# A change to a kernel

A Trainium2 kernel in raw Bass. Each change is traced through the code before it is run; then its result is given, and at the end why.

## The inputs

The reference program's inputs, by name, type and shape:

~~~text
L0_attn_hidden_states: float32 [2, 1024, 256]
L0_attn_Wx: float32 [128, 256]
L0_attn_bx: float32 [128]
L0_attn_Wz: float32 [512, 256]
L0_attn_bz: float32 [512]
L0_attn_conv_w: float32 [512, 1, 4]
L0_attn_conv_b: float32 [512]
L0_attn_WB: float32 [128, 256]
L0_attn_WC: float32 [512, 256]
L0_attn_Wdt_down: float32 [128, 256]
L0_attn_Wdt: float32 [512, 128]
L0_attn_bdt: float32 [512]
L0_attn_A_log: float32 [512, 16]
L0_attn_D: float32 [512]
L0_attn_Wout: float32 [256, 512]
L0_attn_bout: float32 [256]
L0_ffn_gate_kernel: float32 [256, 8]
L0_ffn_w0_kernel: float32 [8, 256, 512]
L0_ffn_w1_kernel: float32 [8, 256, 512]
L0_ffn_wo_kernel: float32 [8, 512, 256]
L0_c: float32 [2, 256]
L0_wmod: float32 [256, 1536]
~~~

## The kernel

This version passes the check below. Parts that the changes do not touch are left out, as marked.

~~~python
from contextlib import ExitStack
import numpy as np
import concourse.bass as bass
from concourse import mybir
F32 = mybir.dt.float32
BF16 = mybir.dt.bfloat16
U32 = mybir.dt.uint32
I32 = mybir.dt.int32
ALU = mybir.AluOpType
ACT = mybir.ActivationFunctionType
AX = mybir.AxisListType
P = 128
NB = 2
L = 1024
DM = 256
DIN = 512
# ... lines 17 to 19 left out
NE = 8
MLP = 512
T = NB * L
NT = T // P
NTB = L // P
KD = DM // P
CH = DIN // P
HF = 512
BLK = P // DS
NG = NB * CH
# ... lines 30 to 35 left out
RC = 4
NS = (2 * T - NE) // P + NE
EPS = 1e-5
XW = DM + 5
BX, CB, BDT, DD, BZ, CW, AL = 0, CH, 2 * CH, 3 * CH, 4 * CH, 5 * CH, 5 * CH + CH * DC
# ... lines 41 to 48 stand in the diff
        def sb(name, shape, dt=F32):
# ... lines 50 to 56 stand in the diff
        PS = ctx.enter_context(nc.psum_tensor("PS", [P, 8, HF], F32))
        x_tok = sb("x_tok", [P, NT, DM])
        hT = sb("hT", [P, KD, T])
        uT = sb("uT", [P, NB * CH, L])
        col = sb("col", [P, NCOL])
# ... lines 62 to 66 left out
        ident = sb("ident", [P, P])
        iota8 = sb("iota8", [P, NE])
        iota_s = sb("iota_s", [P, NS])
        tri_f = sb("tri_f", [P, P])
        zrow = sb("zrow", [P, ZS * XW])
        since = sb("since", [P, 1])
        Dcol = sb("Dcol", [P, NB * CH])
        modc = sb("modc", [P, 6 * KD, NB])
        grow = sb("grow", [P, NB, 4, DM])
        row = sb("row", [P, DM])
# ... lines 77 to 85 stand in the diff
        btab = sb("btab", [P, NS])
        ptab = sb("ptab", [P, NS], U32)
        nhalf = sb("nhalf", [P, NT])
        stat = sb("stat", [P, NT, 6])
# ... lines 90 to 96 stand in the diff
            def take(n, dt=F32):
                words = n if dt is not BF16 else n // 2
                a = area[:, at[0]:at[0] + words]
                at[0] += words
                assert at[0] <= size, at[0]
                return a if dt is F32 else a.bitcast(dt)
            return take
        take = carve(Y, NB * CH * L)
# ... lines 105 to 116 left out
        take = carve(pool, POOL)
# ... lines 118 to 130 left out
        szT = Y[:, :].rearrange("p (g n) -> p g n", n=L)
        take = carve(pool, POOL)
# ... lines 133 to 135 left out
        du = take(2 * L).rearrange("p (r n) -> p r n", r=2)
        dbu = take(2 * L).rearrange("p (r n) -> p r n", r=2)
        hst = take(2 * L).rearrange("p (r n) -> p r n", r=2)
        prod = take(RC * L).rearrange("p (r n) -> p r n", r=RC)
        crep = hT[:, :, :].rearrange("p k n -> p (k n)").rearrange("p (r n) -> p r n", r=RC)
# ... lines 141 to 169 stand in the diff
        xgT = take(2 * KD * P).rearrange("p (r k n) -> p r k n", r=2, k=KD)
        sil = take(2 * MLP).rearrange("p (r n) -> p r n", r=2)
        inter = take(2 * MLP).rearrange("p (r n) -> p r n", r=2)
        intT = take(2 * MLP).rearrange("p (r k n) -> p r k n", r=2, k=KM)
        yo = take(2 * DM).rearrange("p (r n) -> p r n", r=2)
        gsel = take(2 * DM).rearrange("p (r n) -> p r n", r=2)
        x_in, small_in, w_in, sels_in = sem("x_in"), sem("small_in"), sem("w_in"), sem("sels_in")
        silu_c, c_wide, mod_mm, mod_step = sem("silu_c"), sem("c_wide"), sem("mod_mm"), sem("mod_step")
# ... lines 178 to 185 left out
        sp_abs, sp_exp, sp_w, sp_ln, sp_k, sp_sub, sp_min = (
            sem(n) for n in ("sp_abs", "sp_exp", "sp_w", "sp_ln", "sp_k", "sp_sub", "sp_min"))
        dt_free, delta_done, du_done = sem("dt_free"), sem("delta_done"), sem("du_done")
        B_hi, B_rest, B_mid, B_lo = (sem(n) for n in ("B_hi", "B_rest", "B_mid", "B_lo"))
        B_out, C_out = sem("B_out"), [sem("C_out0"), sem("C_out1")]
        a_over, b_over, c_over, passed = sem("a_over"), sem("b_over"), sem("c_over"), sem("passed")
        sel_done, stk_free = sem("sel_done"), sem("stk_free")
        stk_in, crep_in = [sem("stk_in0"), sem("stk_in1")], [sem(f"crep_in{h}") for h in range(RC)]
# ... lines 194 to 204 stand in the diff
        x2_out, noted, meta_done, gsel_done, yo_free, added = (sem(n) for n in ("x2_out", "noted", "meta_done", "gsel_done", "yo_free", "added"))
# ... lines 206 to 212 stand in the diff
        @block.sync
        def _(sp):
            sp.dma_start(x_tok[:, :, :], x_dram).then_inc(x_in, 16)
            sp.dma_start(cT_sb, cT.rearrange("(k p) n -> p k n", p=P)).then_inc(small_in, 16)
            sp.dma_start(wmod_sb, wmod.rearrange("(k p) n -> p k n", p=P)).then_inc(small_in, 16)
            sp.dma_start(ident[:, :], consts[:, 0:P]).then_inc(small_in, 16)
            sp.dma_start(iota8[:, :], consts[:, CI8:CI8 + NE]).then_inc(small_in, 16)
# ... lines 220 to 229 left out
            for dst, src in ((wdd_sb, wdd), (wB_sb, wB), (wC_sb, wC), (wz_sb[:, :, :], wz),
                             (wout_sb[:, :, :], wout), (gate_sb[:, :, :], gate)):
                sp.dma_start(dst, src.rearrange("(k p) n -> p k n", p=P)).then_inc(w_in, 16)
            sp.dma_start(wdt_sb, wdt).then_inc(w_in, 16)
            sp.dma_start(row[:, :], rows).then_inc(w_in, 16)
            sp.wait_ge(acol_turned, 1)
            sp.dma_start(A_dram.rearrange("(n k) s -> n (k s)", k=BLK), aturn).then_inc(acol_out, 16)
            sp.dma_start(state_rows[0:PARTS * 32, :], sels.rearrange("p (j m) -> p j m", j=4)[:, :, 0:BLK]).then_inc(sels_in, 16)
# ... lines 238 to 246 stand in the diff
            sp.sem_inc(B_out, 16)
            sp.wait_ge(mod_step, 9)
            with sp.Fori(0, NB) as b:
                def C_to_dram(c):
                    sp.wait_ge(C_copied, b * CH + (c + 2))
                    sp.dma_start(C_dram[bass.ds(b * DIN + c * P, P), :], C_st[:, c % 2, :]).then_inc(C_out[c % 2], 16)
# ... lines 253 to 261 left out
                sp.dma_start(B_dram[bass.ds(b * DXB, P), :, :], B_parts).then_inc(B_out, 16)
                for c in range(CH):
# ... lines 264 to 271 stand in the diff
                             B_dram[bass.ds((g2 * 2 + r) * 32, 32), :, :].rearrange("i a n -> a i n")).then_inc(stk_in[r], 16)
            def C_of(g2, last):
                for r in range(2):
                    for k in range(DS):
                        sp.wait_ge(prod_done, g2 * (2 * DS) + (r * DS + k + 1))
# ... lines 277 to 282 stand in the diff
            B_of(0, 0)
            with sp.Fori(0, NG // 2 - 1) as g2:
                C_of(g2, False)
            C_of(NG // 2 - 1, True)
            sp.wait_ge(b_over, 4)
# ... lines 288 to 313 stand in the diff
            pe.transpose(PS[0:DIN // BLK, 7, 0:P], col[:, AL:NCOL], ident[:, :]).then_inc(acol_mm, 1)
# ... lines 315 to 445 left out
            with pe.Fori(0, NG // 2 - 1) as g2:
                blocks_of(g2, False)
# ... lines 448 to 476 stand in the diff
                pe.wait_ge(xT_done, s2 * 2 + (r + 1))
                for k in range(KD):
                    m = pe.transpose(PS[:, 0, P * k:P * k + P], xg[:, r, P * k:P * k + P], ident[:, :])
# ... lines 480 to 497 left out
            def outward(s2, r):
# ... lines 499 to 501 left out
                for k in range(KM):
# ... lines 503 to 509 stand in the diff
            pe.sem_inc(inter_done, 2)
            pe.sem_inc(iT_done, 1)
            pe.sem_inc(yo_done, 2)
# ... lines 513 to 531 left out
        def _(act):
# ... lines 533 to 615 left out
            def skip(g2, r):
                chunk = uT[:, bass.ds(g2 * 2 + r, 1), :]
# ... lines 618 to 627 left out
            with act.Fori(1, NG // 2) as g2:
                decays_of(g2, False)
# ... lines 630 to 643 stand in the diff
                act.wait_ge(h01_mm, s2 * 2 + (r + 1))
                act.activation(xgT[:, r], PS[:, 0, 0:DM].rearrange("p (k n) -> p k n", k=KD),
                               ACT.Copy).then_inc(xT_done, 1)
            def silu_h(s2, r):
# ... lines 648 to 654 stand in the diff
            silu_h(0, 0)
            with act.Fori(0, SPAIRS) as s2:
# ... lines 657 to 663 left out
        def _(dve):
# ... lines 665 to 712 left out
            with dve.Fori(0, NB) as b:
                for j in range(2):
                    dve.wait_ge(turned, b * 2 + (j + 1))
                    for t in range(4):
                        at = b * NTB + (4 * j + t)
# ... lines 718 to 720 left out
            with dve.Fori(0, NB) as b:
# ... lines 722 to 728 left out
                def delta_of(c):
# ... lines 730 to 735 left out
                    chunk = delta[:, bass.ds(b * CH + c, 1), :]
# ... lines 737 to 762 left out
                delta_of(2)
# ... lines 764 to 769 stand in the diff
                n = r * DS + k
# ... lines 771 to 774 left out
                dve.tensor_tensor(dbu[:, k % 2, :], pair(4), du[:, r, :], ALU.mult).then_inc(dbu_done, 1)
            def scan(g2, r, k):
# ... lines 777 to 780 left out
                dve.tensor_tensor_scan(hst[:, k % 2, :], pair(2 * (k % 2)), dbu[:, k % 2, :], 0.0,
                                       ALU.mult, ALU.add).then_inc(scan_done, 1)
            with dve.Fori(0, NG // 2) as g2:
                for r in range(2):
# ... lines 785 to 787 left out
                        scan(g2, r, k - 1)
# ... lines 789 to 916 stand in the diff
                dve.wait_ge(h01_mm, s2 * 2 + (r + 3))
                dve.wait_ge(iT_mm, s2 * 2 + (r + 1))
                dve.tensor_tensor(inter[:, r, :], sil[:, r, :], PS[:, 3 + 2 * r, :], ALU.mult).then_inc(inter_done, 1)
            def take_inter(s2, r):
                dve.wait_ge(iT_mm, s2 * 2 + (r + 3))
                dve.wait_ge(oe_mm, s2 * 2 + (r + 1))
                dve.tensor_copy(intT[:, r].rearrange("p k n -> p (k n)"), PS[:, 1, :]).then_inc(iT_done, 1)
            def noted_of(s2, r):
                slot = bass.ds(s2 * 2 + r, 1)
# ... lines 926 to 932 left out
            def leave(s2, r):
                slot = bass.ds(s2 * 2 + r, 1)
                dve.wait_ge(meta_done, s2 * 8 + 4 * (r + 1))
                dve.wait_ge(yo_done, s2 * 2 + (r + 1))
                dve.scalar_tensor_tensor(gsel[:, r, :], grow[:, 1, 1, :], btab[:, slot], grow[:, 0, 1, :],
                                         ALU.mult, ALU.add).then_inc(gsel_done, 1)
                dve.wait_ge(gsel_done, s2 * 2 + (r + 1))
                dve.wait_ge(oe_mm, s2 * 2 + (r + 3))
# ... lines 941 to 949 stand in the diff
            noted_of(0, 1)
            gate_h(0, 0)
            with dve.Fori(0, SPAIRS) as s2:
# ... lines 953 to 967 left out
        def _(gp):
# ... lines 969 to 976 left out
            def times_u(g2, r):
                gp.tensor_tensor(du[:, r:r + 1, :], delta[:, bass.ds(g2 * 2 + r, 1), :], uT[:, bass.ds(g2 * 2 + r, 1), :],
                                 ALU.mult).then_inc(du_done, 1)
            def weigh(g2, r, k):
                n = r * DS + k
                gp.wait_ge(scan_done, g2 * (2 * DS) + (n + 3))
# ... lines 983 to 1022 stand in the diff
                gp.wait_ge(yo_done, 2 + slot + 1)
                if slot:
                    gp.wait_ge(added, 16 * slot)
                    gp.sem_inc(yo_free, 1)
                gp.indirect_dma_start(out=out, out_offset=bass.IndirectOffsetOnAxis(ap=ptab[:, slot:slot + 1], axis=0),
                                      in_=yo[:, slot % 2, :], in_offset=None, bounds_check=T - 1, oob_is_err=False,
                                      compute_op=ALU.add).then_inc(added, 16)
            gp.wait_ge(added, 16 * NS)
def kernel(**inputs):
# ... lines 1032 to 1036 left out
    at = {k.replace("attn_", ""): v for k, v in a.items()}
# ... lines 1038 to 1066 left out
    for name, v in arrays.items():
        v = _np.ascontiguousarray(v)
        feeds[f"in_{name}"] = v
        args.append(nc.dram_tensor(f"in_{name}", v.shape, _mybir.dt.from_np(v.dtype), kind="ExternalInput").ap())
    args.append(nc.dram_tensor("out", (T, DM), _mybir.dt.float32, kind="ExternalOutput").ap())
# ... lines 1072 to 1074 left out
~~~

## The check

Each version is built for the chip and then run in the instruction-level simulator with its race detector on. The run must end, and the outputs must be finite and agree with the reference within bounds. A version can fail by a data race, a semaphore race, a deadlock, NaN or inf, wrong values, a read of memory that it has not written, or a refusal by the build. The simulator fills memory that was never written with NaN and refuses most reads of bytes that still belong to an earlier tile.

## Change 1, to the kernel above

~~~diff
--- before.py
+++ after.py
@@ -41,8 +41,12 @@
 NCOL = AL + DIN // BLK
 CI8, CIS, CYW, CTRI = P, P + NE, P + NE + NS, P + NE + NS + 2 * P - BLK
 SPAIRS = (NS - 3) // 2
-ZS = 3
-assert NS % 2 and NS % ZS == 0
+XR = NE * T + 8 * P
+ZS = 4
+NZ = XR // (ZS * P)
+NQ = 4
+TQ = NT // NQ
+assert NS % 2 and XR % (ZS * P) == 0 and NZ >= NG * 4
 def adaln_mamba_moe(nc, x, cols, rows, consts, sels, cT, wmod, wx, wz, wB, wC, wdd, wdt, wout, gate, w0, w1, wo, out):
     ctx = ExitStack()
     with ctx:
@@ -50,7 +54,7 @@
             return ctx.enter_context(nc.sbuf_tensor(name, shape, dt))
         def sem(name):
             return ctx.enter_context(nc.semaphore(name))
-        xs_dram = nc.dram_tensor("expert_in_scratch", (NS * P, XW), F32, kind="Internal").ap()
+        xs_dram = nc.dram_tensor("expert_in_scratch", (XR, XW), F32, kind="Internal").ap()
         B_dram = nc.dram_tensor("B_parts_scratch", (NB * DXB, PARTS, L), BF16, kind="Internal").ap()
         A_dram = nc.dram_tensor("A_scratch", (DIN, DS), F32, kind="Internal").ap()
         C_dram = nc.dram_tensor("C_scratch", (NB * DIN, L), F32, kind="Internal").ap()
@@ -77,9 +81,11 @@
         gate_sb = sb("gate_sb", [P, KD, NE])
         wz_sb = sb("wz_sb", [P, KD, DIN])
         wout_sb = sb("wout_sb", [P, CH, DM])
+        wout0 = sb("wout0", [P, CH, DM])
         w12 = sb("w12", [P, 4, NT])
         posu = sb("posu", [P, 2, NT], U32)
         etab = sb("etab", [P, NS], I32)
+        rtab = sb("rtab", [P, NS], I32)
         ef = sb("ef", [P, NS])
         wsel = sb("wsel", [P, NS])
         wtab = sb("wtab", [P, NS])
@@ -90,7 +96,7 @@
         mv = sb("mv", [P, NT, 2])
         rstd = sb("rstd", [P, NT])
         Y = sb("Y", [P, NB * CH * L])
-        POOL = 20 * 1024
+        POOL = 2 * NE * KD * MLP + NT * XW
         pool = sb("pool", [P, POOL])
         def carve(area, size):
             at = [0]
@@ -141,29 +147,31 @@
         take = carve(pool, POOL)
         w0_sb = take(NE * KD * MLP).rearrange("p (e k n) -> p e k n", e=NE, k=KD)
         w1_sb = take(NE * KD * MLP).rearrange("p (e k n) -> p e k n", e=NE, k=KD)
-        v_st = take(2 * DIN).rearrange("p (r k n) -> p r k n", r=2, k=CH)
-        x2n = take(2 * DM).rearrange("p (r n) -> p r n", r=2)
-        x2m = take(2 * DM).rearrange("p (r n) -> p r n", r=2)
+        h2row = take(NT * XW).rearrange("p (t n) -> p t n", t=NT)
+        take = carve(hT[:, :, :].rearrange("p k n -> p (k n)"), KD * T)
+        x2n = take(TQ * DM).rearrange("p (r n) -> p r n", r=TQ)
         h2s = take(2 * KD * P).rearrange("p (r k n) -> p r k n", r=2, k=KD)
         top8 = take(NT * 8).rearrange("p (t n) -> p t n", t=NT)
-        idxf = take(NT * 8).rearrange("p (t n) -> p t n", t=NT)
         i8 = take(NT * 8, U32).rearrange("p (t n) -> p t n", t=NT)
+        idx2 = take(NT * 2).rearrange("p (q i t) -> p q i t", q=NQ, i=2)
         lgt = take(NT * NE).rearrange("p (t n) -> p t n", t=NT)
-        oh = take(2 * NT * NE).rearrange("p (r t n) -> p r t n", r=2, t=NT)
-        take = carve(Y, NB * CH * L)
-        ohs = take(NT * NE, BF16)
+        oh = take(2 * NT * NE).rearrange("p (q i t n) -> p q i t n", q=NQ, i=2, t=TQ)
+        ohp = take(2 * NT * NE).rearrange("p (q i t n) -> p q i t n", q=NQ, i=2, t=TQ)
+        ohs = take(NT * NE, BF16).rearrange("p (t n) -> p t n", t=NT)
+        sums = take(NQ * NE, BF16).rearrange("p (q n) -> p q n", q=NQ)
+        gsum = take(NQ * NE).rearrange("p (q n) -> p q n", q=NQ)
         tri = take(P, BF16)
         ones = take(P, BF16)
-        tots = take(NT * NE).rearrange("p (t n) -> p t n", t=NT)
-        pre = take((NT + 1) * NE).rearrange("p (t n) -> p t n", t=NT + 1)
+        onef = take(NE)
+        e_rows = take(NE)
+        place = take(NT * NE).rearrange("p (t n) -> p t n", t=NT)
+        posf = take(2 * NT).rearrange("p (q i t) -> p q i t", q=NQ, i=2)
         cnt = take(NE)
         cnti = take(NE, I32)
-        off = take(NE + 1)
-        offr = take(NE)
-        place = take(NT * NE).rearrange("p (t n) -> p t n", t=NT)
-        ohp = take(2 * NT * NE).rearrange("p (r t n) -> p r t n", r=2, t=NT)
-        posf = take(2 * NT).rearrange("p (r t) -> p r t", r=2)
-        h2row = uT[:, :, :].rearrange("p c n -> p (c n)")[:, 0:NT * XW].rearrange("p (t n) -> p t n", t=NT)
+        off = take(NE)
+        fall = take(NE)
+        reach = take((NE - 1) * NS).rearrange("p (j s) -> p j s", s=NS)
+        rf = take(NS)
         wo_sb = Y[:, :].rearrange("p (e k n) -> p e k n", e=NE, k=KM)
         take = carve(uT[:, :, :].rearrange("p c n -> p (c n)"), NB * CH * L)
         xg = take(2 * XW).rearrange("p (r n) -> p r n", r=2)
@@ -194,11 +202,13 @@
         brep_mm, exp_done, dbu_done, ud_done = sem("brep_mm"), sem("exp_done"), sem("dbu_done"), sem("ud_done")
         scan_done, prod_done, ysum_done, yev_done = sem("scan_done"), sem("prod_done"), sem("ysum_done"), sem("yev_done")
         d_done, zero_rows, xs_zeroed, z_mm, sz_done = (sem(n) for n in ("d_done", "zero_rows", "xs_zeroed", "z_mm", "sz_done"))
-        v_done, o_mm, x2_step, aggr2_done, rstd2_done = (
-            sem(n) for n in ("v_done", "o_mm", "x2_step", "aggr2_done", "rstd2_done"))
-        m_step, kept, h2_mm, h2_done, g_mm = (sem(n) for n in ("m_step", "kept", "h2_mm", "h2_done", "g_mm"))
-        route_step, count_mm, ex_done, max_done, index_done = (
-            sem(n) for n in ("route_step", "count_mm", "ex_done", "max_done", "index_done"))
+        folded, gated, bout_done = (sem(n) for n in ("folded", "gated", "bout_done"))
+        regated = sem("regated")
+        o_mm, x2_step, stat2_done, aggr2_done, rstd2_done, centred = (
+            sem(n) for n in ("o_mm", "x2_step", "stat2_done", "aggr2_done", "rstd2_done", "centred"))
+        h2_rows, h2_mm, h2_done, g_mm = (sem(n) for n in ("h2_rows", "h2_mm", "h2_done", "g_mm"))
+        route_step, gap_done, ex_done, max_done, index_done, picked, rank_mm, rank_read, count_mm = (
+            sem(n) for n in ("route_step", "gap_done", "ex_done", "max_done", "index_done", "picked", "rank_mm", "rank_read", "count_mm"))
         w01_in, wo_in, sent, xg_in = sem("w01_in"), sem("wo_in"), sem("sent"), [sem("xg_in0"), sem("xg_in1")]
         xT_mm, xT_done, h0_mm, h01_mm, sil_done, inter_done = (sem(n) for n in ("xT_mm", "xT_done", "h0_mm", "h01_mm", "sil_done", "inter_done"))
         iT_mm, iT_done, oe_mm, yo_done = (sem(n) for n in ("iT_mm", "iT_done", "oe_mm", "yo_done"))
@@ -206,7 +216,6 @@
         placed = sem("placed")
         def pair(bank):
             return PS[:, bank:bank + 2, :].rearrange("p a n -> p (a n)")
-        ROUTE = dict(gap=5, picked=8, weights=14)
         x_dram = x.rearrange("(t p) n -> p t n", p=P)
         out_dram = out.rearrange("(t p) n -> p t n", p=P)
         block = ctx.enter_context(nc.Block())
@@ -238,9 +247,6 @@
             sp.wait_ge(zero_rows, 4)
             sp.wait_ge(acol_out, 16)
             sp.dma_start(acol[:, :, :], A_dram.rearrange("(c p) s -> p c s", p=P)).then_inc(acol_in, 16)
-            for i in range(NS // ZS):
-                sp.dma_start(xs_dram[ZS * P * i:ZS * P * i + ZS * P, :].rearrange("(n p) c -> p n c", p=P),
-                             zrow[:, :].rearrange("p (n c) -> p n c", c=XW)).then_inc(xs_zeroed, 16)
             for r in range(2):
                 sp.sem_inc(C_out[r], 16)
                 sp.sem_inc(taps_in[r], 16)
@@ -264,8 +270,14 @@
                     C_to_dram(c)
             for landed, n in [(B_out, NB)] + [(o, NB * CH // 2) for o in C_out]:
                 sp.wait_ge(landed, 16 * (1 + n))
+            def zeros(i):
+                sp.dma_start(xs_dram[bass.ds(i * (ZS * P), ZS * P), :].rearrange("(n p) c -> p n c", p=P),
+                             zrow[:, :].rearrange("p (n c) -> p n c", c=XW)).then_inc(xs_zeroed, 16)
             sp.wait_ge(a_over, 4)
             sp.sem_inc(stk_free, 1)
+            sp.wait_ge(zero_rows, 4)
+            for i in range(NG * 4, NZ):
+                zeros(i)
             sp.sem_inc(prod_done, RC)
             def B_of(g2, r):
                 sp.dma_start(stk[0:PARTS * 32, r, :],
@@ -277,6 +289,8 @@
                         sp.dma_start(crep[:, k % RC, :],
                                      C_dram.rearrange("(h s) n -> h s n", s=DS)[bass.ds((g2 * 2 + r) * HC, HC), k, :]
                                      .unsqueeze(1).broadcast_to([HC, DS, L])).then_inc(crep_in[k % RC], 16)
+                        if k % 4 == 2:
+                            zeros((g2 * 2 + r) * 4 + k // 4)
                         if k == DS // 2 and not (last and r == 1):
                             sp.wait_ge(stk_free, g2 * 2 + (r + 1))
                             B_of(g2 + r, 1 - r)
@@ -288,26 +302,30 @@
             for dst, src in ((w0_sb, w0), (w1_sb, w1)):
                 for e in range(NE):
                     sp.dma_start(dst[:, e], src[e].rearrange("(k p) n -> p k n", p=P)).then_inc(w01_in, 16)
-            sp.wait_ge(x2_step, 4 * NT)
-            for t in range(4):
-                sp.dma_start(out_dram[:, 4 * t:4 * t + 4, :], x_tok[:, 4 * t:4 * t + 4, :]).then_inc(x2_out, 16)
-            sp.wait_ge(c_over, 4)
+            for q in range(NQ):
+                tiles = slice(TQ * q, TQ * q + TQ)
+                sp.wait_ge(x2_step, TQ * q + TQ)
+                sp.dma_start(out_dram[:, tiles, :], x_tok[:, tiles, :]).then_inc(x2_out, 16)
+            sp.wait_ge(c_over, 3)
             for e in range(NE):
                 sp.dma_start(wo_sb[:, e], wo[e].rearrange("(k p) n -> p k n", p=P)).then_inc(wo_in, 16)
             sp.wait_ge(sent, 16 * 2 * NT)
-            def rows_in(slot, r):
-                sp.dma_start(xg[:, r, :], xs_dram[bass.ds(slot * P, P), :]).then_inc(xg_in[r], 16)
-            rows_in(0, 0)
-            rows_in(1, 1)
+            def row_of(slot):
+                return sp.value_load(rtab[0:1, bass.ds(slot, 1)], min_val=0, max_val=XR - P)
+            def rows_in(first, r):
+                sp.dma_start(xg[:, r, :], xs_dram[bass.ds(first, P), :]).then_inc(xg_in[r], 16)
+            rows_in(row_of(0), 0)
+            rows_in(row_of(1), 1)
             with sp.Fori(0, SPAIRS) as s2:
                 for r in range(2):
+                    first = row_of(s2 * 2 + (r + 2))
                     sp.wait_ge(xT_mm, s2 * 2 + (r + 1))
                     sp.sem_inc(passed, 1)
                     sp.wait_ge(meta_done, s2 * 8 + 4 * (r + 1))
-                    rows_in(s2 * 2 + (r + 2), r)
+                    rows_in(first, r)
             sp.wait_ge(xT_mm, NS - 2)
             sp.wait_ge(meta_done, 4 * (NS - 2))
-            rows_in(NS - 1, 0)
+            rows_in(row_of(NS - 1), 0)
         @block.tensor
         def _(pe):
             pe.wait_ge(small_in, 16 * 7)
@@ -448,29 +466,59 @@
             blocks_of(NG // 2 - 1, True)
             pe.drain().then_inc(b_over, 1)
             pe.wait_ge(b_over, 4)
-            with pe.Fori(0, NT // 2) as t:
-                for j in range(2):
-                    pe.wait_ge(v_done, t * 2 + (j + 1))
-                    for k in range(CH):
-                        m = pe.matmul(PS[:, j, 0:DM], v_st[:, j, k, :], wout_sb[:, k, :], start=k == 0, stop=k == CH - 1)
-                    m.then_inc(o_mm, 1)
-            pe.sem_inc(h2_done, 2)
-            with pe.Fori(0, NT // 2) as t:
-                for j in range(2):
-                    pe.wait_ge(m_step, t * 4 + (2 * j + 2))
-                    pe.wait_ge(h2_done, t * 2 + (j + 1))
-                    for k in range(KD):
-                        m = pe.transpose(PS[:, 2 + j, P * k:P * k + P], x2m[:, j, P * k:P * k + P], ident[:, :])
-                    m.then_inc(h2_mm, 1)
-                for j in range(2):
-                    pe.wait_ge(h2_done, t * 2 + (j + 3))
-                    for k in range(KD):
-                        m = pe.matmul(PS[:, 4, bass.ds(t * (2 * NE) + j * NE, NE)], h2s[:, j, k, :], gate_sb[:, k, :],
-                                      start=k == 0, stop=k == KD - 1)
-                    m.then_inc(g_mm, 1)
-            pe.wait_ge(route_step, ROUTE["picked"])
-            pe.matmul(PS[:, 6, 0:NT * NE], tri, ohs, start=True, stop=True)
-            pe.matmul(PS[:, 7, 0:NT * NE], ones, ohs, start=True, stop=True).then_inc(count_mm, 1)
+            pe.wait_ge(folded, 2)
+            def outward_y(t):
+                b, at = t // NTB, t % NTB * P
+                if t == NTB:
+                    pe.wait_ge(gated, CH * NB)
+                if t >= 4:
+                    pe.wait_ge(x2_step, t - 3)
+                for k in range(CH):
+                    m = pe.matmul(PS[:, t % 4, 0:DM], uT[:, b * CH + k, at:at + P], (wout0, wout_sb)[b][:, k, :],
+                                  start=k == 0, stop=k == CH - 1)
+                m.then_inc(o_mm, 1)
+            def turn_h2(t):
+                pe.wait_ge(h2_rows, t + 1)
+                if t >= 2:
+                    pe.wait_ge(h2_done, t - 1)
+                for k in range(KD):
+                    m = pe.transpose(PS[:, 4 + t % 2, P * k:P * k + P], h2row[:, t, P * k:P * k + P], ident[:, :])
+                m.then_inc(h2_mm, 1)
+            def logits(t):
+                q, i = t // TQ, t % TQ
+                pe.wait_ge(h2_done, t + 1)
+                if q >= 2 and i == 0:
+                    pe.wait_ge(rank_read, q - 1)
+                for k in range(KD):
+                    m = pe.matmul(PS[:, 6 + q % 2, NE * i:NE * i + NE], h2s[:, t % 2, k, :], gate_sb[:, k, :],
+                                  start=k == 0, stop=k == KD - 1)
+                m.then_inc(g_mm, 1)
+            def ranks(q):
+                pe.wait_ge(picked, q + 1)
+                for i in range(TQ + (q == NQ - 1)):
+                    to = PS[:, 6 + q % 2, P + NE * i:P + NE * i + NE]
+                    parts = [(ones, ohs[:, TQ * q + j, :]) for j in range(i)]
+                    if q:
+                        parts.append((ones, sums[:, q, :]))
+                    if i < TQ:
+                        parts.append((tri, ohs[:, TQ * q + i, :]))
+                    for n, (w, rhs) in enumerate(parts):
+                        m = pe.matmul(to, w, rhs, start=n == 0, stop=n == len(parts) - 1)
+                m.then_inc(rank_mm, 1)
+            for t in range(TQ):
+                outward_y(t)
+            for stage in range(NQ + 3):
+                if 0 <= stage - 3 < NQ:
+                    ranks(stage - 3)
+                for i in range(TQ):
+                    if stage < NQ - 1:
+                        outward_y(TQ * (stage + 1) + i)
+                for i in range(TQ):
+                    t = TQ * (stage - 1) + i
+                    if 0 <= t < NT:
+                        turn_h2(t)
+                    if 0 < t <= NT:
+                        logits(t - 1)
             pe.drain().then_inc(c_over, 1)
             def turn(s2, r):
                 pe.wait_ge(xg_in[r], s2 * 16 + 16)
@@ -503,7 +551,7 @@
                     m = pe.matmul(PS[:, 6 + r, 0:DM], intT[:, r, k, :],
                                   wo_sb[:, bass.ds(e, 1), k, :].rearrange("p e n -> p (e n)"), start=k == 0, stop=k == KM - 1)
                 m.then_inc(oe_mm, 1)
-            pe.wait_ge(c_over, 4)
+            pe.wait_ge(c_over, 3)
             pe.wait_ge(w01_in, 16 * 2 * NE)
             pe.wait_ge(wo_in, 16 * NE)
             pe.sem_inc(xT_done, 1)
@@ -630,14 +678,22 @@
             leave(NG // 2 - 1, 1)
             act.drain().then_inc(b_over, 1)
             act.wait_ge(b_over, 4)
-            act.sem_inc(g_mm, 2)
-            with act.Fori(0, NT // 2) as t:
-                for j in range(2):
-                    act.wait_ge(h2_mm, t * 2 + (j + 3))
-                    act.wait_ge(g_mm, t * 2 + (j + 1))
-                    act.activation(h2s[:, j], PS[:, 2 + j, 0:DM].rearrange("p (k n) -> p k n", k=KD), ACT.Copy).then_inc(h2_done, 1)
-            act.wait_ge(route_step, ROUTE["gap"])
-            act.activation(w12[:, 1, :], w12[:, 0, :], ACT.Exp).then_inc(ex_done, 1)
+            def take_h2(t):
+                act.wait_ge(h2_mm, t + 1)
+                if t >= 2:
+                    act.wait_ge(g_mm, t - 1)
+                act.activation(h2s[:, t % 2], PS[:, 4 + t % 2, 0:DM].rearrange("p (k n) -> p k n", k=KD), ACT.Copy).then_inc(h2_done, 1)
+            def gap_exp(q):
+                tiles = slice(TQ * q, TQ * q + TQ)
+                act.wait_ge(gap_done, q + 1)
+                act.activation(w12[:, 1, tiles], w12[:, 0, tiles], ACT.Exp).then_inc(ex_done, 1)
+            for q in range(NQ):
+                if q >= 2:
+                    gap_exp(q - 2)
+                for t in range(TQ * q, TQ * q + TQ):
+                    take_h2(t)
+            gap_exp(NQ - 2)
+            gap_exp(NQ - 1)
             act.drain().then_inc(c_over, 1)
             def take_rows(s2, r):
                 act.wait_ge(xT_mm, s2 * 2 + (r + 1))
@@ -648,7 +704,7 @@
                 act.wait_ge(h0_mm, s2 * 2 + (r + 1))
                 act.wait_ge(inter_done, s2 * 2 + (r + 1))
                 act.activation(sil[:, r, :], PS[:, 2 + 2 * r, :], ACT.Silu).then_inc(sil_done, 1)
-            act.wait_ge(c_over, 4)
+            act.wait_ge(c_over, 3)
             act.sem_inc(h01_mm, 2)
             take_rows(0, 0)
             take_rows(0, 1)
@@ -764,6 +820,18 @@
                 delta_of(3)
             dve.wait_ge(col_done, NB)
             dve.tensor_scalar(negA[:, :, :], negA[:, :, :], -1.0, None, ALU.mult).then_inc(col_done, 1)
+            dve.wait_ge(w_in, 16 * 10)
+            dve.wait_ge(mod_step, 9)
+            ga = [grow[:, b, 0, :].unsqueeze(1) for b in range(NB)]
+            dve.tensor_tensor(wout0[:, :, :], wout_sb[:, :, :], ga[0].broadcast_to([P, CH, DM]), ALU.mult).then_inc(folded, 1)
+            dve.wait_ge(folded, 1)
+            dve.tensor_tensor(wout_sb[:, :, :], wout_sb[:, :, :], ga[1].broadcast_to([P, CH, DM]), ALU.mult).then_inc(folded, 1)
+            dve.wait_ge(folded, 2)
+            for b in range(NB):
+                mine = x_tok[:, NTB * b:NTB * b + NTB, :]
+                dve.tensor_tensor(grow[:, b, 0, :], grow[:, b, 0, :], row[:, :], ALU.mult).then_inc(bout_done, 1)
+                dve.wait_ge(bout_done, 2 * b + 1)
+                dve.tensor_tensor(mine, mine, ga[b].broadcast_to([P, NTB, DM]), ALU.add).then_inc(bout_done, 1)
             dve.drain().then_inc(a_over, 1)
             dve.wait_ge(a_over, 4)
             def drive(g2, r, k):
@@ -789,128 +857,142 @@
                     scan(g2, r, DS - 1)
             dve.drain().then_inc(b_over, 1)
             dve.wait_ge(b_over, 4)
-            y4 = uT[:, :, :].rearrange("p (b c) n -> p b c n", b=NB)
-            sz4 = szT.rearrange("p (b c) n -> p b c n", b=NB)
-            dve.sem_inc(o_mm, 2)
-            with dve.Fori(0, NB) as b:
-                def gated(t, j):
-                    def tokens(a):
-                        return a[:, bass.ds(b, 1), :, bass.ds(t * (2 * P) + j * P, P)].rearrange("p b c n -> p (b c) n")
-                    dve.wait_ge(o_mm, b * NTB + t * 2 + (j + 1))
-                    dve.tensor_tensor(v_st[:, j], tokens(y4), tokens(sz4), ALU.mult).then_inc(v_done, 1)
-                def attended(t, j, following):
-                    rows_j = x_tok[:, bass.ds(b * NTB + t * 2 + j, 1), :]
-                    at = b * (4 * NTB) + t * 8 + 4 * j
-                    dve.wait_ge(o_mm, b * NTB + t * 2 + (j + 3))
-                    dve.tensor_tensor(x2n[:, j, :], PS[:, j, 0:DM], row[:, :], ALU.add).then_inc(x2_step, 1)
-                    if following:
-                        gated(t + 1, j)
-                    dve.wait_ge(x2_step, at + 1)
-                    dve.tensor_tensor(x2n[:, j:j + 1, :], x2n[:, j:j + 1, :], grow[:, bass.ds(b, 1), 0, :], ALU.mult).then_inc(x2_step, 1)
-                    dve.wait_ge(x2_step, at + 2)
-                    dve.tensor_tensor(rows_j, rows_j, x2n[:, j:j + 1, :], ALU.add).then_inc(x2_step, 1)
-                    dve.wait_ge(x2_step, at + 3)
-                    dve.sem_inc(passed, 1)
-                    dve.bn_stats(stat[:, bass.ds(b * NTB + t * 2 + j, 1), :], rows_j).then_inc(x2_step, 1)
-                gated(0, 0)
-                gated(0, 1)
-                with dve.Fori(0, NTB // 2 - 1) as t:
-                    attended(t, 0, True)
-                    attended(t, 1, True)
-                attended(NTB // 2 - 1, 0, False)
-                attended(NTB // 2 - 1, 1, False)
-            dve.wait_ge(x2_step, 4 * NT)
-            for t in range(NT):
-                dve.bn_aggr(mv[:, t, :], stat[:, t, :]).then_inc(aggr2_done, 1)
-            dve.wait_ge(rstd2_done, 2)
-            dve.sem_inc(h2_mm, 2)
-            dve.sem_inc(kept, 2)
-            with dve.Fori(0, NB) as b:
-                with dve.Fori(0, NTB // 2) as t:
-                    for j in range(2):
-                        tile = b * NTB + t * 2 + j
-                        row_j = slice(j, j + 1)
-                        dve.scalar_tensor_tensor(x2n[:, row_j, :], x_tok[:, bass.ds(tile, 1), :], mv[:, bass.ds(tile, 1), 0],
-                                                 grow[:, bass.ds(b, 1), 2, :], ALU.subtract, ALU.mult).then_inc(m_step, 1)
-                        dve.wait_ge(m_step, b * (2 * NTB) + t * 4 + (2 * j + 1))
-                        dve.wait_ge(h2_mm, b * NTB + t * 2 + (j + 1))
-                        dve.wait_ge(kept, b * NTB + t * 2 + (j + 1))
-                        dve.scalar_tensor_tensor(x2m[:, row_j, :], x2n[:, row_j, :], rstd[:, bass.ds(tile, 1)],
-                                                 grow[:, bass.ds(b, 1), 3, :], ALU.mult, ALU.add).then_inc(m_step, 1)
+            last = NG - 1
+            dve.tensor_tensor(uT[:, last, :], uT[:, last, :], szT[:, last, :], ALU.mult).then_inc(gated, 1)
             route = [0]
             def step(ins):
                 ins.then_inc(route_step, 1)
                 route[0] += 1
             def settled():
                 dve.wait_ge(route_step, route[0])
-            dve.wait_ge(g_mm, 2 + NT)
-            step(dve.tensor_copy(lgt.rearrange("p t n -> p (t n)"), PS[:, 4, 0:NT * NE]))
             step(dve.tensor_copy(tri, tri_f[:, :]))
             step(dve.memset(ones, 1.0))
+            step(dve.memset(onef, 1.0))
+            step(dve.tensor_scalar(e_rows, iota8[:, :], float(T), None, ALU.mult))
+            def added_y(t):
+                dve.wait_ge(o_mm, t + 1)
+                dve.tensor_tensor(x_tok[:, t, :], PS[:, t % 4, 0:DM], x_tok[:, t, :], ALU.add).then_inc(x2_step, 1)
+            def measured(t):
+                dve.wait_ge(x2_step, t + 1)
+                dve.bn_stats(stat[:, t, :], x_tok[:, t, :]).then_inc(stat2_done, 1)
+            def gathered(t):
+                dve.wait_ge(stat2_done, t + 1)
+                dve.bn_aggr(mv[:, t, :], stat[:, t, :]).then_inc(aggr2_done, 1)
+            def centre(t):
+                if t >= TQ:
+                    dve.wait_ge(h2_rows, t - TQ + 1)
+                dve.wait_ge(aggr2_done, t + 1)
+                dve.scalar_tensor_tensor(x2n[:, t % TQ, :], x_tok[:, t, :], mv[:, t, 0:1], grow[:, t // NTB, 2, :],
+                                         ALU.subtract, ALU.mult).then_inc(centred, 1)
+            def h2_of(t):
+                dve.wait_ge(centred, t + 1)
+                dve.wait_ge(rstd2_done, 2 * (t // TQ) + 2)
+                dve.scalar_tensor_tensor(h2row[:, t, 0:DM], x2n[:, t % TQ, :], rstd[:, t:t + 1], grow[:, t // NTB, 3, :],
+                                         ALU.mult, ALU.add).then_inc(h2_rows, 1)
+            def pick(q):
+                tiles = slice(TQ * q, TQ * q + TQ)
+                dve.wait_ge(g_mm, TQ * q + TQ)
+                step(dve.tensor_copy(lgt[:, tiles, :].rearrange("p t n -> p (t n)"), PS[:, 6 + q % 2, 0:TQ * NE]))
+                settled()
+                for t in range(TQ * q, TQ * q + TQ):
+                    dve.max(top8[:, t, :], lgt[:, t, :]).then_inc(max_done, 1)
+                for t in range(TQ * q, TQ * q + TQ):
+                    dve.wait_ge(max_done, t + 1)
+                    dve.max_index(i8[:, t, :], top8[:, t, :], lgt[:, t, :]).then_inc(index_done, 1)
+                dve.tensor_tensor(w12[:, 0, tiles], top8[:, tiles, 1], top8[:, tiles, 0], ALU.subtract).then_inc(gap_done, 1)
+                dve.wait_ge(index_done, TQ * q + TQ)
+                step(dve.tensor_copy(idx2[:, q].rearrange("p i t -> p t i"), i8[:, tiles, 0:2]))
+                settled()
+                step(dve.tensor_tensor(oh[:, q], iota8[:, :].unsqueeze(1).unsqueeze(1).broadcast_to([P, 2, TQ, NE]),
+                                       idx2[:, q].unsqueeze(3).broadcast_to([P, 2, TQ, NE]), ALU.is_equal))
+                settled()
+                step(dve.tensor_tensor(ohs[:, tiles, :], oh[:, q, 0], oh[:, q, 1], ALU.add))
+                settled()
+                dve.sem_inc(picked, 1)
+                if q < NQ - 1:
+                    step(dve.tensor_reduce(gsum[:, q, :], ohs[:, tiles, :].rearrange("p t n -> p n t"), AX.X, ALU.add))
+                    settled()
+                    if q:
+                        step(dve.tensor_tensor(sums[:, q + 1, :], sums[:, q, :], gsum[:, q, :], ALU.add))
+                    else:
+                        step(dve.tensor_copy(sums[:, q + 1, :], gsum[:, q, :]))
+            def weights(q):
+                tiles = slice(TQ * q, TQ * q + TQ)
+                dve.wait_ge(ex_done, q + 1)
+                step(dve.tensor_scalar(w12[:, 2, tiles], w12[:, 1, tiles], 1.0, None, ALU.add))
+                step(dve.tensor_copy(h2row[:, tiles, DM + 2], idx2[:, q, 0, :]))
+                settled()
+                step(dve.reciprocal(w12[:, 2, tiles], w12[:, 2, tiles]))
+                settled()
+                step(dve.tensor_tensor(h2row[:, tiles, DM + 4], w12[:, 1, tiles], w12[:, 2, tiles], ALU.mult))
+                settled()
+                step(dve.tensor_tensor(h2row[:, tiles, DM + 3], w12[:, 2, tiles], h2row[:, tiles, DM + 4], ALU.subtract))
+            def place_of(q):
+                tiles = slice(TQ * q, TQ * q + TQ)
+                dve.wait_ge(rank_mm, q + 1)
+                step(dve.tensor_tensor(place[:, tiles, :], PS[:, 6 + q % 2, P:P + TQ * NE].rearrange("p (t n) -> p t n", n=NE),
+                                       e_rows.unsqueeze(1).broadcast_to([P, TQ, NE]), ALU.add))
+                settled()
+                dve.sem_inc(rank_read, 1)
+                step(dve.tensor_tensor(ohp[:, q], oh[:, q], place[:, tiles, :].unsqueeze(1).broadcast_to([P, 2, TQ, NE]), ALU.mult))
+                settled()
+                step(dve.tensor_reduce(posf[:, q], ohp[:, q], AX.X, ALU.add))
+                settled()
+                step(dve.tensor_copy(posu[:, :, tiles], posf[:, q]))
+                settled()
+                dve.sem_inc(placed, 1)
+            for stage in range(NQ + 3):
+                if stage < NQ:
+                    first = TQ * stage
+                    added_y(first)
+                    added_y(first + 1)
+                    measured(first)
+                    added_y(first + 2)
+                    measured(first + 1)
+                    added_y(first + 3)
+                    measured(first + 2)
+                    gathered(first)
+                    measured(first + 3)
+                    for t in range(first + 1, first + TQ):
+                        gathered(t)
+                if 0 <= stage - 3 < NQ - 2:
+                    weights(stage - 3)
+                    place_of(stage - 3)
+                if 0 <= stage - 1 < NQ:
+                    first = TQ * (stage - 1)
+                    for t in range(first, first + TQ):
+                        centre(t)
+                    for t in range(first, first + TQ):
+                        h2_of(t)
+                if 0 <= stage - 2 < NQ:
+                    pick(stage - 2)
+                if stage >= NQ + 1:
+                    weights(stage - 3)
+                    place_of(stage - 3)
+            step(dve.tensor_copy(cnt, PS[:, 6 + (NQ - 1) % 2, P + TQ * NE:P + TQ * NE + NE]))
             settled()
-            for t in range(NT):
-                dve.max(top8[:, t, :], lgt[:, t, :]).then_inc(max_done, 1)
-            for t in range(NT):
-                dve.wait_ge(max_done, t + 1)
-                dve.max_index(i8[:, t, :], top8[:, t, :], lgt[:, t, :]).then_inc(index_done, 1)
-            dve.wait_ge(index_done, NT)
-            step(dve.tensor_copy(idxf, i8))
-            step(dve.tensor_tensor(w12[:, 0, :], top8[:, :, 1], top8[:, :, 0], ALU.subtract))
-            assert route[0] == ROUTE["gap"]
-            settled()
-            for i in range(2):
-                step(dve.tensor_tensor(oh[:, i], iota8[:, :].unsqueeze(1).broadcast_to([P, NT, NE]),
-                                       idxf[:, :, i:i + 1].broadcast_to([P, NT, NE]), ALU.is_equal))
-            settled()
-            step(dve.tensor_tensor(ohs, oh[:, 0].rearrange("p t n -> p (t n)"), oh[:, 1].rearrange("p t n -> p (t n)"), ALU.add))
-            assert route[0] == ROUTE["picked"]
-            dve.wait_ge(ex_done, 1)
-            step(dve.tensor_scalar(w12[:, 2, :], w12[:, 1, :], 1.0, None, ALU.add))
-            settled()
-            step(dve.reciprocal(w12[:, 2, :], w12[:, 2, :]))
-            settled()
-            step(dve.tensor_tensor(w12[:, 3, :], w12[:, 1, :], w12[:, 2, :], ALU.mult))
-            step(dve.tensor_copy(h2row[:, :, DM + 2], idxf[:, :, 0]))
-            settled()
-            step(dve.tensor_tensor(h2row[:, :, DM + 3], w12[:, 2, :], w12[:, 3, :], ALU.subtract))
-            step(dve.tensor_copy(h2row[:, :, DM + 4], w12[:, 3, :]))
-            assert route[0] == ROUTE["weights"]
-            dve.wait_ge(count_mm, 1)
-            step(dve.tensor_copy(tots.rearrange("p t n -> p (t n)"), PS[:, 7, 0:NT * NE]))
-            step(dve.memset(pre[:, 0, :], 0.0))
-            for t in range(NT):
-                settled()
-                step(dve.tensor_tensor(pre[:, t + 1, :], pre[:, t, :], tots[:, t, :], ALU.add))
-            settled()
-            step(dve.tensor_scalar(cnti, pre[:, NT, :], float(P - 1), None, ALU.add))
+            step(dve.tensor_scalar(cnti, cnt, float(P - 1), None, ALU.add))
             settled()
             step(dve.tensor_scalar(cnti, cnti, 7, None, ALU.arith_shift_right))
             settled()
             step(dve.tensor_copy(cnt, cnti))
-            step(dve.memset(off[:, 0:1], 0.0))
-            for e in range(NE - 1):
-                settled()
-                step(dve.tensor_tensor(off[:, e + 1:e + 2], off[:, e:e + 1], cnt[:, e:e + 1], ALU.add))
             settled()
-            step(dve.tensor_scalar(offr, off[:, 0:NE], float(P), None, ALU.mult))
-            step(dve.tensor_scalar(ef[:, :], iota_s[:, :], off[:, 1:2], None, ALU.is_ge))
-            step(dve.tensor_tensor(place, PS[:, 6, 0:NT * NE].rearrange("p (t n) -> p t n", n=NE), pre[:, 0:NT, :], ALU.add))
-            for e in range(2, NE):
-                settled()
-                step(dve.scalar_tensor_tensor(ef[:, :], iota_s[:, :], off[:, e:e + 1], ef[:, :], ALU.is_ge, ALU.add))
+            step(dve.tensor_tensor_scan(off, onef, cnt, 0.0, ALU.mult, ALU.add))
+            step(dve.tensor_scalar(fall, cnt, float(-P), float(T), ALU.mult, ALU.add))
+            settled()
+            step(dve.tensor_tensor(reach, iota_s[:, :].unsqueeze(1).broadcast_to([P, NE - 1, NS]),
+                                   off[:, 0:NE - 1].unsqueeze(2).broadcast_to([P, NE - 1, NS]), ALU.is_ge))
+            settled()
+            step(dve.tensor_reduce(ef[:, :], reach.rearrange("p j s -> p s j"), AX.X, ALU.add))
             settled()
             step(dve.tensor_copy(etab[:, :], ef[:, :]))
-            step(dve.tensor_tensor(place, place, offr.unsqueeze(1).broadcast_to([P, NT, NE]), ALU.add))
+            step(dve.tensor_tensor(reach, reach, fall[:, 0:NE - 1].unsqueeze(2).broadcast_to([P, NE - 1, NS]), ALU.mult))
             settled()
-            for i in range(2):
-                step(dve.tensor_tensor(ohp[:, i], oh[:, i], place, ALU.mult))
+            step(dve.tensor_reduce(rf, reach.rearrange("p j s -> p s j"), AX.X, ALU.add))
             settled()
-            for i in range(2):
-                step(dve.tensor_reduce(posf[:, i, :], ohp[:, i], AX.X, ALU.add))
+            step(dve.scalar_tensor_tensor(rf, iota_s[:, :], float(P), rf, ALU.mult, ALU.add))
             settled()
-            step(dve.tensor_copy(posu[:, :, :], posf))
-            settled()
-            dve.sem_inc(placed, 1)
+            step(dve.tensor_copy(rtab[:, :], rf))
             dve.drain().then_inc(c_over, 1)
             def gate_h(s2, r):
                 dve.wait_ge(sil_done, s2 * 2 + (r + 1))
@@ -941,9 +1023,9 @@
                 dve.wait_ge(yo_free, s2 * 2 + (r + 1))
                 dve.scalar_tensor_tensor(yo[:, r, :], PS[:, 6 + r, 0:DM], wtab[:, slot], gsel[:, r, :],
                                          ALU.mult, ALU.mult).then_inc(yo_done, 1)
-            dve.tensor_tensor(grow[:, 1, 1, :], grow[:, 1, 1, :], grow[:, 0, 1, :], ALU.subtract).then_inc(noted, 1)
-            dve.wait_ge(c_over, 4)
-            dve.wait_ge(noted, 3)
+            dve.tensor_tensor(grow[:, 1, 1, :], grow[:, 1, 1, :], grow[:, 0, 1, :], ALU.subtract).then_inc(regated, 1)
+            dve.wait_ge(c_over, 3)
+            dve.wait_ge(regated, 1)
             dve.sem_inc(iT_mm, 2)
             dve.sem_inc(oe_mm, 2)
             noted_of(0, 0)
@@ -983,40 +1065,51 @@
                 gp.wait_ge(crep_in[k % RC], g2 * (2 * DS // RC * 16) + (n // RC + 1) * 16)
                 gp.wait_ge(ysum_done, g2 * (2 * DS) + (n + 1))
                 gp.tensor_tensor(prod[:, k % RC, :], hst[:, k % 2, :], crep[:, k % RC, :], ALU.mult).then_inc(prod_done, 1)
-            def weighed_of(g2, last):
+            def gate_y(g2, r):
+                chunk = bass.ds(g2 * 2 + r, 1)
+                gp.wait_ge(yev_done, g2 * 2 + (r + 2))
+                gp.sem_inc(passed, 1)
+                gp.tensor_tensor(uT[:, chunk, :], uT[:, chunk, :], szT[:, chunk, :], ALU.mult).then_inc(gated, 1)
+            def weighed_of(g2, last, start):
                 for r in range(2):
                     for k in range(DS):
                         weigh(g2, r, k)
+                        if k == 2 * RC + 1 and not (start and r == 0):
+                            gate_y(g2 - (1 - r), 1 - r)
                         if k == RC and not (last and r == 1):
                             gp.wait_ge(dbu_done, g2 * (2 * DS) + (r * DS + 1))
                             times_u(g2 + r, 1 - r)
             gp.sem_inc(ysum_done, RC)
             times_u(0, 0)
-            with gp.Fori(0, NG // 2 - 1) as g2:
-                weighed_of(g2, False)
-            weighed_of(NG // 2 - 1, True)
+            weighed_of(0, False, True)
+            with gp.Fori(1, NG // 2 - 1) as g2:
+                weighed_of(g2, False, False)
+            weighed_of(NG // 2 - 1, True, False)
             gp.drain().then_inc(b_over, 1)
             gp.wait_ge(b_over, 4)
-            gp.wait_ge(aggr2_done, NT)
-            gp.tensor_scalar(rstd[:, :], mv[:, :, 1], EPS, None, ALU.add).then_inc(rstd2_done, 1)
-            gp.wait_ge(rstd2_done, 1)
-            gp.tensor_tensor(rstd[:, :], rstd[:, :], nhalf[:, :], ALU.pow).then_inc(rstd2_done, 1)
-            gp.memset(h2row[:, 0:NTB, DM + 1], 0.0).then_inc(noted, 1)
-            gp.memset(h2row[:, NTB:NT, DM + 1], 1.0)
+            gp.memset(h2row[:, 0:NTB, DM + 1], 0.0)
+            gp.memset(h2row[:, NTB:NT, DM + 1], 1.0).then_inc(noted, 1)
             gp.tensor_scalar(h2row[:, :, DM], iota_s[:, 0:NT], float(-P), since[:, :], ALU.mult, ALU.add).then_inc(noted, 1)
-            with gp.Fori(0, NT // 2) as t:
-                for j in range(2):
-                    gp.wait_ge(m_step, t * 4 + (2 * j + 2))
-                    gp.sem_inc(passed, 1)
-                    gp.tensor_copy(h2row[:, bass.ds(t * 2 + j, 1), 0:DM], x2m[:, j:j + 1, :]).then_inc(kept, 1)
-            gp.wait_ge(kept, 2 + NT)
-            gp.drain().then_inc(c_over, 1)
-            gp.wait_ge(placed, 1)
-            gp.wait_ge(xs_zeroed, 16 * NS // ZS)
-            for t in range(NT):
-                for i in range(2):
-                    gp.indirect_dma_start(out=xs_dram, out_offset=bass.IndirectOffsetOnAxis(ap=posu[:, i, t:t + 1], axis=0),
-                                          in_=h2row[:, t, :], in_offset=None).then_inc(sent, 16)
+            def rstd_of(q):
+                tiles = slice(TQ * q, TQ * q + TQ)
+                gp.wait_ge(aggr2_done, TQ * q + TQ)
+                gp.tensor_scalar(rstd[:, tiles], mv[:, tiles, 1], EPS, None, ALU.add).then_inc(rstd2_done, 1)
+                gp.wait_ge(rstd2_done, 2 * q + 1)
+                gp.tensor_tensor(rstd[:, tiles], rstd[:, tiles], nhalf[:, tiles], ALU.pow).then_inc(rstd2_done, 1)
+            def send(q):
+                gp.wait_ge(placed, q + 1)
+                for t in range(TQ * q, TQ * q + TQ):
+                    for i in range(2):
+                        gp.indirect_dma_start(out=xs_dram, out_offset=bass.IndirectOffsetOnAxis(ap=posu[:, i, t:t + 1], axis=0),
+                                              in_=h2row[:, t, :], in_offset=None).then_inc(sent, 16)
+            for q in range(NQ - 1):
+                rstd_of(q)
+            gp.wait_ge(noted, 2)
+            gp.wait_ge(xs_zeroed, 16 * NZ)
+            send(0)
+            rstd_of(NQ - 1)
+            for q in range(1, NQ):
+                send(q)
             gp.wait_ge(x2_out, 16 * 4)
             gp.sem_inc(yo_free, 2)
             for slot in range(NS):
~~~

### Trace

**Step 1. Inventory, in diff order.**
- Constants: XR, ZS 3 to 4, NZ, NQ, TQ. `xs_dram` grows to XR rows.
- Tensors: `wout0` and `rtab` are new. POOL becomes 2·NE·KD·MLP + NT·XW.
- Carves: `h2row` moves from `uT` to `pool`. Routing buffers move from `pool` and `Y` to `hT`.
- Semaphores: `v_done`, `m_step` and `kept` go; `folded`, `gated`, `bout_done`, `regated`, `stat2_done`, `centred`, `h2_rows`, `gap_done`, `picked`, `rank_mm`, `rank_read` come.
- sp: zeroing spread over the scan phase, out rows by quarter, `c_over` 3, `row_of`.
- PE: `outward_y` banks 0-3, `turn_h2` banks 4-5, `logits` and `ranks` banks 6-7.
- ACT: `take_h2`, `gap_exp`.
- DVE: gate folding, staged routing, `rtab`.
- Pool: `gate_y`, `rstd_of`, `send` by quarter.

**Step 2. Constants and carves.** T=2048, NT=16, NG=8, NS=31+8=39. XR=16384+1024=17408, and 17408/512=34=NZ, at least 32, so the assert holds. The `hT` carve in words: x2n 1024, h2s 1536, top8 1664, i8 1792, idx2 1824, lgt 1952, oh 2208, ohp 2464, ohs 2528, sums 2544, gsum 2576, tri and ones 2704, onef and e_rows 2720, place 2848, posf 2880, cnt, cnti, off and fall 2912, reach 3185, rf 3224. That is below 4096. Pool is 16384+4176=20560, exactly what its last carve takes.

**Step 3. Does SBUF still hold it?** Growth is about 4096+1044+320+156 bytes. The printed tensors come to roughly 210,000 bytes against about 212,992 usable by the Trainium skill's SBUF page. Lines 62 to 66 are left out, so the total cannot be formed. This stays a risk.

**Step 4. Zeroing.** `zeros((g2 * 2 + r) * 4 + k // 4)` runs at k=2,6,10,14. Chunk 0 gives 0..3, chunk 3 gives 12..15, chunk 7 gives 28..31; 32 and 33 are issued first. That is 34 DMAs, and Pool waits `16 * NZ`, the full total, before `send(0)`. The fill of `zrow` is not shown; sp waits `zero_rows` 4.

**Step 5. Folding.** `wout0` reads `wout_sb` before the in-place multiply, separated by `folded` 1. `grow[:, b, 0, :]` changes only after `folded` 2. `bout_done` waits are 1 and 3, each the producer's count. The algebra is ga·(y·W + bias) + x, unchanged. Is `w_in` 160 reachable? Printed increments give eight, and lines 220-229 are left out, so two more may stand there. Whether `mod_step` 9 covers `grow` is likewise unseen. Both waits rest on unseen lines.

**Step 6. Gating.** `gate_y` covers chunk 0 at g2=0,r=1; chunk 1 at g2=1,r=0; chunks 5 and 6 at g2=3. That makes seven, and DVE does `last`=7 after `b_over`. PE starts after `b_over` 4, so chunks 0..3 are gated; at t=8 it waits `gated` 8, the whole total from both engines. `yev_done, g2 * 2 + (r + 2)` for chunk c wants c+2, which fits a preset of one; that preset and the place of ACT's `leave` are in left-out lines.

**Step 7. PE against DVE for projection.** PE t=4 waits `x2_step` 1, so bank 0 has been read by `added_y(0)`. t=15 waits 12, bank 3 read by t=11. `added_y` has one PSUM input. `measured` waits t+1, `gathered` waits `stat2_done`, `centre` waits `aggr2_done`, and reuses slot t%4 only after `h2_rows` t-3. The VectorE page warns that same-engine order does not make a read after a write safe, and each pair here has its wait.

**Step 8. Can the stages deadlock?** PE stage 1: outward 8..11 need `x2_step` 5..8 from DVE stage 1, then turns 0..3 need `h2_rows` 1..4 from the same stage, fed by Pool's `rstd_of(0)`. PE stage 2 does turn 4, then logits 3, giving `g_mm` 4, which `pick(0)` in DVE stage 2 awaits after its `h2_of(7)`. PE stage 3 opens with `ranks(0)` on `picked` 1; DVE stage 3 `place_of(0)` takes `rank_mm` 1. ACT `gap_exp(0)` precedes take 8 and needs only `gap_done` 1. Stage 4: `h2_of(12)` needs `rstd2_done` 8; Pool's `rstd_of(3)` follows `send(0)`, which needs `placed` 1 from stage 3. Stage 5: logits 15 then `pick(3)`, before `weights(2)`. Stage 6: `ranks(3)`, `place_of(3)`. No cycle appears.

**Step 9. Banks 6 and 7: does PE write while DVE reads?** Logits of group 2 open with `rank_read` 1, after `place_of(0)` has settled its bank 6 read. Group 3 opens with `rank_read` 2. `ranks(q)` waits `picked` q+1, after the `lgt` copy. Banks 4 and 5 wait `h2_done` t-1, and `h2s` waits `g_mm` t-1. The start flag clears a bank's bits, but each accumulation closes before the next opens, so nothing partial is lost.

**Step 10. Rank values.** q=0,i=0 has only `tri`. q=2,i=1 has one ones×ohs, ones×sums[2], tri. The fifth pass of q=3 sums four tiles plus sums[3], the full count, at P+32..P+39, where `cnt` reads. `sums[:, q]` was written in `pick(q-1)` and is settled before `picked` q+1. Its values reach at most 12, exact in bf16; the reduce writes F32.

**Step 11. Operand rank.** `oh[:, q]` has three free dims [2,4,8], and the skill's DVE scalar-operands page gives tensor_tensor three 3-D patterns, partitions apart. Legal.

**Step 12. `rtab`.** Inclusive `off` from the scan equals the old off[e+1]. Row = s·128 + Σ(2048−128·cnt) over reached experts, the start of slot s's 128 rows in that expert's block. Top-2 choices differ, so expert 7 has at most 16 tiles and `off[6]` is at least 16: slot 38 starts at most at 14336+22·128=17152, below 17280. The read ends inside XR in zeroed rows.

**Step 13. Barrier of three.** Pool leaves `c_over`. Its last read of `Y` is before `b_over`, so `wo_sb` may load after DVE's drain. sp reads `rtab` after `c_over` 3. `xg` overwrites `uT` only after all `sent`. `h2row` lies past w0 and w1.

**Step 14. `noted`.** Pool now gives 2 and waits 2; the first memset has no increment, but each Pool core works in order, so the second's completion covers it. `regated` takes DVE's share. Lines 926-932 are unseen; the `meta_done` count of 4 per slot suggests that they use that semaphore instead.

**Step 15. Weighing.** No printed line gives a fault. The riskiest new access is `gate_y` writing `uT` during the scan, closed by the `yev_done` wait as far as shown; space and `w_in` 160 remain open. The forecast is that the version will pass.

Verdict before the run: it passes the check (chance of passing: 77 in 100).

### Result

The version passed the check. It also gave the right result on a Trainium2 chip.

## Why change 1 passed

A near version deadlocked:

~~~text
DeadlockException: Deadlock detected!
simulate(): machine quiescent with 58 timeline(s) still parked — deadlock:
  core 0 I-1609: parked on SemWait { wait: SyncWait { sync_type: semaphore, id: 189, ant_name: Some("h2_rows"), wait_mode: sem_ge_imm, wait_value: Some(1), wait_reg: None }, receive_overhead_ns: 29 }
  core 0 I-2973: parked on SemWait { wait: SyncWait { sync_type: semaphore, id: 190, ant_name: Some("h2_mm"), wait_mode: sem_ge_imm, wait_value: Some(1), wait_reg: None }, receive_overhead_ns: 8 }
[cut]
~~~

From that version to this one:

~~~diff
--- before.py
+++ after.py
@@ -506,10 +506,13 @@
                         m = pe.matmul(to, w, rhs, start=n == 0, stop=n == len(parts) - 1)
                 m.then_inc(rank_mm, 1)
+            for t in range(TQ):
+                outward_y(t)
             for stage in range(NQ + 3):
+                if 0 <= stage - 3 < NQ:
+                    ranks(stage - 3)
                 for i in range(TQ):
-                    if stage < NQ:
-                        outward_y(TQ * stage + i)
-                    if i == 1 and 0 <= stage - 3 < NQ:
-                        ranks(stage - 3)
+                    if stage < NQ - 1:
+                        outward_y(TQ * (stage + 1) + i)
+                for i in range(TQ):
                     t = TQ * (stage - 1) + i
                     if 0 <= t < NT:
@@ -685,10 +688,10 @@
                 act.wait_ge(gap_done, q + 1)
                 act.activation(w12[:, 1, tiles], w12[:, 0, tiles], ACT.Exp).then_inc(ex_done, 1)
-            for q in range(NQ + 1):
-                for i in range(TQ):
-                    if q < NQ:
-                        take_h2(TQ * q + i)
-                    if i == 1 and q >= 2:
-                        gap_exp(q - 2)
+            for q in range(NQ):
+                if q >= 2:
+                    gap_exp(q - 2)
+                for t in range(TQ * q, TQ * q + TQ):
+                    take_h2(t)
+            gap_exp(NQ - 2)
             gap_exp(NQ - 1)
             act.drain().then_inc(c_over, 1)
@@ -947,8 +950,4 @@
                     added_y(first + 2)
                     measured(first + 1)
-                if 0 <= stage - 3 < NQ - 2:
-                    weights(stage - 3)
-                    place_of(stage - 3)
-                if stage < NQ:
                     added_y(first + 3)
                     measured(first + 2)
@@ -957,4 +956,7 @@
                     for t in range(first + 1, first + TQ):
                         gathered(t)
+                if 0 <= stage - 3 < NQ - 2:
+                    weights(stage - 3)
+                    place_of(stage - 3)
                 if 0 <= stage - 1 < NQ:
                     first = TQ * (stage - 1)
~~~

The easiest place to break is the handshake between PE and DVE in the first stages. `h2_of(0)` gives `h2_rows` 1 only after DVE's stage 1 has run `added_y(4)` to `added_y(7)`, which wait `o_mm` 5 to 8.

In this version `for t in range(TQ): outward_y(t)` and then `outward_y(TQ * (stage + 1) + i)` put projections 0 to 7 on PE before stage 1. Stage 1 issues 8 to 11 before `turn_h2(0)`. Those need `x2_step` 5 to 8, which DVE gives before `centre(0)`.

The near version issued `outward_y(TQ * stage + i)` and the turn in one trip of the loop. PE did `outward_y(4)`, then waited `h2_rows` 1 in `turn_h2(0)`. DVE waited `o_mm` 6 in `added_y(5)`, but `outward_y(5)` stood behind that turn.

The message prints `h2_rows` at 1 (I-1609, likely PE) and `h2_mm` at 1 (I-2973, likely ACT in `take_h2(0)`). DVE's line is cut, so its `o_mm` wait comes from the code. The rule also comes from the code: an in-order queue must not wait for a result whose producer needs an instruction later in that queue. The ACT and DVE reorderings are not needed to explain this first stop; neither was run alone.

The trace in hindsight. Step 8 decided it: "outward 8..11 need `x2_step` 5..8 from DVE stage 1, then turns 0..3". It did not spell out that 4 to 7 were already issued in stage 0, the fact the near version lacked. Steps 3, 5, 6 and 14 rested on left-out lines; step 14's remark on `meta_done` was a guess. The pass settles that the space fits and that the `w_in` 160, `mod_step` 9 and `yev_done` waits can be met. That `mod_step` 9 covers `grow`, and where `leave` stands, remain unprinted; the run reported no race there.

To carry over. When a change interleaves two stages of a software pipeline on one in-order queue, list for the first overlapping trip what the consumer engine needs before it releases the queue's next wait, and check that all of it is issued ahead of that wait.
